# Moving the streaming x-tile loads from the sync engine's DMA queue to the scalar engine's queue

A Trainium2 kernel in raw Bass, reviewed for correctness before it was run.

## The reference

~~~python
import numpy as np
import jax
import jax.numpy as jnp
def _softmax(x, axis=-1):
    return jax.nn.softmax(x, axis=axis)
def _gelu(x):
    return jax.nn.gelu(x, approximate=True)
def _silu(x):
    return jax.nn.silu(x)
def _sigmoid(x):
    return jax.nn.sigmoid(x)
def _layernorm(x, axis=-1, eps=1e-05):
    m = jnp.mean(x, axis=axis, keepdims=True)
    v = jnp.var(x, axis=axis, keepdims=True)
    return (x - m) / jnp.sqrt(v + eps)
def _scatter_add(tgt, idx, src, axis=0):
    return tgt.at[idx].add(src)
def _segment_sum(src, seg, n):
    return jax.ops.segment_sum(src, seg, n)
kernel_name = 'mk_gnn_resnorm_d1_gnn_r64_60270e'
def setup_inputs(seed: int=0):
    np.random.seed(seed)
    _w = jnp.asarray
    def _rec_inputs():
        import jax
        import jax.numpy as jnp
        _gk = jax.random.key(seed)
        x = -0.000202 + 1 * jax.random.normal(jax.random.fold_in(_gk, 1), (50000, 128), jnp.float32)
        src = jax.random.randint(jax.random.fold_in(_gk, 2), (12500,), 0, 50000, jnp.int32)
        dst = jnp.minimum((50000 * jax.random.uniform(jax.random.fold_in(_gk, 3), (12500,)) ** 2.0).astype(jnp.int32), 49999)
        _o = jnp.argsort(dst, stable=True)
        src = src[_o]
        dst = dst[_o]
        edge_attr_128 = -5.16925e-05 + 1.00005 * jax.random.normal(jax.random.fold_in(_gk, 11), (12500, 128), jnp.float32)
        return (x, src, dst, edge_attr_128)
    x, src, dst, edge_attr_128 = _rec_inputs()
    def _L0_gnn_setup():
        import jax, jax.numpy as jnp
        import numpy as np
        N_NODES = 50000
        N_EDGES = 12500
        X_DIM = 128
        HID = 128
        IN_CH = X_DIM + HID
        OUT_CH = 128
        key = jax.random.key(seed)
        ks = jax.random.split(key, 10)
        x = jax.random.normal(ks[0], (N_NODES, X_DIM), dtype=jnp.float32)
        edge_index = jax.random.randint(ks[1], (2, N_EDGES), 0, N_NODES, dtype=jnp.int64)
        edge_attr = jax.random.normal(ks[2], (N_EDGES, HID), dtype=jnp.float32)
        def lin(k, fan_in, fan_out):
            k1, k2 = jax.random.split(k)
            bound = 1.0 / np.sqrt(fan_in)
            W = jax.random.uniform(k1, (fan_in, fan_out), minval=-bound, maxval=bound, dtype=jnp.float32)
            b = jax.random.uniform(k2, (fan_out,), minval=-bound, maxval=bound, dtype=jnp.float32)
            return (W, b)
        W0, b0 = lin(ks[3], IN_CH, HID)
        W2, b2 = lin(ks[4], HID, HID)
        W3, b3 = lin(ks[5], HID, OUT_CH)
        return {'x': x, 'edge_index': edge_index, 'edge_attr': edge_attr, 'W0': W0, 'b0': b0, 'W2': W2, 'b2': b2, 'W3': W3, 'b3': b3}
    _L0_gnn_all = _L0_gnn_setup()
    _L0_gnn_in = {k: v for k, v in _L0_gnn_all.items() if k in ('W0', 'b0', 'W2', 'b2', 'W3', 'b3')}
    del _L0_gnn_all
    return {'x': x, 'src': src, 'dst': dst, 'edge_attr_128': edge_attr_128, 'L0_gnn_W0': _L0_gnn_in['W0'], 'L0_gnn_b0': _L0_gnn_in['b0'], 'L0_gnn_W2': _L0_gnn_in['W2'], 'L0_gnn_b2': _L0_gnn_in['b2'], 'L0_gnn_W3': _L0_gnn_in['W3'], 'L0_gnn_b3': _L0_gnn_in['b3']}
def reference(x, src, dst, edge_attr_128, L0_gnn_W0, L0_gnn_b0, L0_gnn_W2, L0_gnn_b2, L0_gnn_W3, L0_gnn_b3):
    import jax
    import jax.numpy as jnp
    def _L0_gnn_ref(x, edge_index, edge_attr, W0, b0, W2, b2, W3, b3):
        import jax, jax.numpy as jnp
        import numpy as np
        N_NODES = 50000
        N_EDGES = 12500
        X_DIM = 128
        HID = 128
        IN_CH = X_DIM + HID
        OUT_CH = 128
        edge_sum = jax.ops.segment_sum(edge_attr, edge_index[0], num_segments=x.shape[0])
        inputs = jnp.concatenate([x, edge_sum], axis=1)
        h = jax.nn.elu(inputs @ W0 + b0)
        h = jax.nn.elu(h @ W2 + b2)
        out = h @ W3 + b3
        return out
    edge_index = jnp.stack([src, dst])
    x = _layernorm(x + _L0_gnn_ref(x, edge_index, edge_attr_128, L0_gnn_W0, L0_gnn_b0, L0_gnn_W2, L0_gnn_b2, L0_gnn_W3, L0_gnn_b3), axis=-1)
    return x
_drawn_inputs = setup_inputs
def setup_inputs(seed=0):
    import zlib
    import numpy as np
    out = dict(_drawn_inputs(seed))
    spreads = {}
    factors = {'L0_gnn_b0': 5.114}
    for name, (base, spread) in spreads.items():
        noise = np.random.default_rng([zlib.crc32(name.encode()), seed]).standard_normal(out[name].shape)
        drawn = base * np.exp(spread * noise) if base else spread * noise
        out[name] = jnp.asarray(drawn.astype(out[name].dtype))
    for name, factor in factors.items():
        out[name] = (out[name] * factor).astype(out[name].dtype)
    return out
~~~

## The kernel before

This version passed the check below.

Parts that the change does not touch are left out, as marked.

~~~python
from contextlib import ExitStack
import concourse.bass as bass
from concourse import mybir
ALU = mybir.AluOpType
ACT = mybir.ActivationFunctionType
AX_X = mybir.AxisListType.X
F32 = mybir.dt.float32
BF16 = mybir.dt.bfloat16
I32 = mybir.dt.int32
P = 128
J = 4
EPS = 1e-5
SKIP = 65536.0
ID_BITS = 14
KEY_MASK = 65535
SIGN = 31
TOP = 2 ** 30
PAD = 2.0 ** 127
def gnn_resnorm(nc, x, src, attr, W0, b0, W2, b2, W3, b3, x_items, pairs, word_rows, key_rows, out):
    N, F = x.shape
    E = src.shape[0]
    EP = 125
    EC = E // EP
    assert F == P and E == EP * EC and EC % J == 0 and EC <= P
    assert N <= KEY_MASK and N < SKIP and E <= 2 ** ID_BITS and E < P * P
    ROWS = J * P
    COLS = J * EP
    ND = -(-N // ROWS)
    NE = EC // J
    WORD_ROWS = -(-E // P)
    ROW_BITS = 9
    assert ROWS == 1 << ROW_BITS
    SLOTS = 4
    SUM_SLOTS = 3
    AHEAD = 3
    Z = 3
    H = 3
    X = 7
    ROOT_SLOTS = 2
    DENSE_BETWEEN = 2
    DENSE_AFTER = 2
    ITEMS = [("dense", d) for d in range(ND - DENSE_BETWEEN * (NE - 1) - DENSE_AFTER)]
# ... lines 43 to 46 left out
    LAST = len(ITEMS)
    ITEMS.append(("last", 0))
    ITEMS += [("dense", d) for d in range(ND - DENSE_AFTER, ND)]
    NI = len(ITEMS)
    DENSE_AT = [c for c in range(NI) if ITEMS[c][0] == "dense"]
    EDGE_AT = [c for c in range(NI) if ITEMS[c][0] == "edge"]
    assert [ITEMS[c][1] for c in DENSE_AT] == list(range(ND)) and [ITEMS[c][1] for c in EDGE_AT] == list(range(NE))
    ALONE = 6
    ROOTS = [(c, c + 1) for c in range(0, NI - ALONE, 2)] + [(c,) for c in range(NI - ALONE, NI)]
    ROOT_OF = [r for r in range(len(ROOTS)) for c in ROOTS[r]]
    assert [c for items in ROOTS for c in items] == list(range(NI))
    LOG = 7
# ... lines 59 to 62 left out
    GROUP = 4
    GROUPS = [first[n:n + GROUP] for n in range(0, len(first), GROUP)]
    TURNED = []
# ... lines 66 to 71 left out
    DONE = [1]
    for group in GROUPS:
        DONE.append(DONE[-1] + len(group))
    NET_AT = [1]
    for group in GROUPS:
        NET_AT.append((NET_AT[-1] + len(group)) % 2)
    OUT_STEP = [c + 7 if len(ROOTS[ROOT_OF[c]]) == 2 else c + 6 for c in range(NI)]
    SORT_AT = 1
    KEY_AT = SORT_AT + len(GROUPS)
    TURN_AT = KEY_AT + 3
    SHIFT_AT = KEY_AT
    MASK_LEAD = 3
    PAIR_X = {2 + 3 * g // 2: g for g in range(NE)}
    PAIR_ATTR = {2 + g: g for g in range(NE)}
    SUM_LEAD = 2
    SUM_AT = [EDGE_AT[g] - SUM_LEAD - (g == NE - 1) for g in range(NE)]
    SUMS = {SUM_AT[g]: g for g in range(NE)}
    END_AT = SUM_AT[-1] + 1
    STEPS_END = NI + 7
    FUSED_FROM = 8
    FUSED_TO = TURN_AT + 6
    WARM_UP = 6
    PROMPT = min(d for d in range(ND) if OUT_STEP[DENSE_AT[d]] > DENSE_AT[ND - 1 - AHEAD])
    assert max(PAIR_X) + 4 < min(SUMS) and TURN_AT + 4 < min(SUMS) - MASK_LEAD
    assert SUM_AT[-1] > EDGE_AT[-2] - 1 and END_AT + 2 == EDGE_AT[-1] and EDGE_AT[-1] + 1 == LAST
    with ExitStack() as ctx:
        def sb(name, shape, dt=F32):
            return ctx.enter_context(nc.sbuf_tensor(name, shape, dt))
        def psum(name):
            return ctx.enter_context(nc.psum_tensor(name, [P, J * P], F32))
        def sem(name):
            return ctx.enter_context(nc.semaphore(name))
# ... lines 104 to 182 left out
        end_sumT = sb("end_sumT", [P, EC])
        x_sb = sb("x_sb", [P, SLOTS, J * P])
        xT = sb("xT", [P, X, J * P])
        e1 = sb("e1", [P, 2, J * P])
# ... lines 187 to 225 left out
        ends_ready = sem("ends_ready")
        same_ready = sem("same_ready")
        same_free = sem("same_free")
        sum_ready = sem("sum_ready")
        parts_ready = sem("parts_ready")
        last_ready = sem("last_ready")
        last_turned = sem("last_turned")
        last_sum_ready = sem("last_sum_ready")
        end_sum_mm = sem("end_sum_mm")
        end_sum_ready = sem("end_sum_ready")
        x_end_loaded = sem("x_end_loaded")
        turn_ready = sem("turn_ready")
        xT_ready = sem("xT_ready")
        edge_xT_ready = sem("edge_xT_ready")
        l1_ready = sem("l1_ready")
        exp1_ready = sem("exp1_ready")
        min1_ready = sem("min1_ready")
        h1_ready = sem("h1_ready")
        l2_ready = sem("l2_ready")
        exp2_ready = sem("exp2_ready")
        min2_ready = sem("min2_ready")
        h2_ready = sem("h2_ready")
        z_ready = sem("z_ready")
        z_seeded = sem("z_seeded")
        means_ready = sem("means_ready")
        shift_split = sem("shift_split")
        shift_turned = sem("shift_turned")
        shift_ready = sem("shift_ready")
        ssq_ready = sem("ssq_ready")
        log_ready = sem("log_ready")
        seed_ready = sem("seed_ready")
        newton_step = sem("newton_step")
        rstd_ready = sem("rstd_ready")
        o_ready = sem("o_ready")
        keyB_loaded = [sem(f"keyB_loaded{k}") for k in range(SLOTS)]
        x_fetched = [sem(f"x_fetched{k}") for k in range(SLOTS)]
        x_paired = [sem(f"x_paired{k}") for k in range(SLOTS)]
        attr_paired = sem("attr_paired")
        pair_got = [sem(f"pair_got{k}") for k in range(SLOTS)]
        dense_out = sem("dense_out")
        x_loaded = [sem(f"x_loaded{k}") for k in range(SLOTS)]
        stored = [sem(f"stored{k}") for k in range(SLOTS)]
        scattered = sem("scattered")
        scatter_on = sem("scatter_on")
        def at_least(eng, semaphore, value):
            if value > 0:
                eng.wait_ge(semaphore, value)
        def got(g):
            return 16 * J * (g // SLOTS + 1)
        def is_dense(c):
            return ITEMS[c][0] == "dense"
        def item_in(c):
            return 0 <= c < NI
        def blocks(c):
            return 1 if c == LAST else J
        def rows(c):
            return P if is_dense(c) else EC if c == LAST else EP
        def cols(c):
            return blocks(c) * rows(c)
        def root_cols(r):
            return (P, 2 * J) if len(ROOTS[r]) == 2 else (rows(ROOTS[r][0]), blocks(ROOTS[r][0]))
        def root_at(c):
            return J * ROOTS[ROOT_OF[c]].index(c)
        def fused(s):
            return FUSED_FROM <= s < KEY_AT and s % 2 == 0 or KEY_AT <= s < FUSED_TO
        def spared(s):
            return s < KEY_AT and not fused(s)
        def below_count(c):
            return sum(spared(n + 1) for n in range(c + 1))
        def run(parts, beside):
            beside = list(beside)
            for part in parts:
                part()
                if beside:
                    beside.pop(0)()
            for part in beside:
                part()
        block = ctx.enter_context(nc.Block())
        @block.sync
        def _(sp):
            sp.dma_start(src_i[0:EP, :], src.rearrange("(p c) -> p c", p=EP)).then_inc(src_loaded, 16)
            sp.dma_start(w0x[:], W0[0:P, :]).then_inc(w0x_loaded, 16)
            for k, b in enumerate((b0, b2, b3)):
                sp.dma_start(b_in[:, k:k + 1], b.rearrange("(p a) -> p a", a=1)).then_inc(b_loaded, 16)
            def rows_of(ap, d):
                first = N - ROWS if d == ND - 1 else d * ROWS
                return ap[first:first + ROWS, :].rearrange("(p j) f -> p (j f)", p=P)
            def load(d):
                if d >= SLOTS:
                    sp.wait_ge(xT_ready, d - SLOTS + 1)
                sp.dma_start(x_sb[:, d % SLOTS, :], x_items[d * P:(d + 1) * P, :]).then_inc(x_loaded[d % SLOTS], 16)
            def store(d):
                sp.wait_ge(o_ready, DENSE_AT[d] + 1)
                if d == ND - 1:
                    sp.wait_ge(stored[(d - 1) % SLOTS], 16 * ((d - 1) // SLOTS + 1))
                sp.dma_start(rows_of(out, d), o_sb[:, d % SLOTS, :]).then_inc(stored[d % SLOTS], 16)
            def confirm(d):
                sp.wait_ge(stored[d % SLOTS], 16 * (d // SLOTS + 1))
                sp.sem_inc(dense_out, 1)
                confirmed[0] = d
            confirmed = [-1]
            def pair_x(g):
                k = g % SLOTS
                sp.wait_ge(x_fetched[k], 16 * J * (g // SLOTS + 1))
                sp.dma_start(pairs.rearrange("(p c) f -> p c f", p=EP)[:, J * g:J * g + J, 0:P],
                             x_early[0:EP, k, :, :]).then_inc(x_paired[k], 16)
            def pair_attr(g):
                last = min(E, ROWS * (g + 1))
                sp.dma_start(pairs[ROWS * g:last, P:2 * P], attr[ROWS * g:last, :]).then_inc(attr_paired, 16)
            def load_keys(g):
                k = g % SLOTS
                at_least(sp, same_ready, J * (g - SLOTS + 1))
                sp.dma_start(keyB[:, k, :],
                             key_rows[g * COLS:g * COLS + COLS].rearrange("(a e) -> a e", a=1).to_broadcast([P, COLS]))\
                    .then_inc(keyB_loaded[k], 16)
            for c in range(1, AHEAD):
                load(c)
            sp.dma_start(w0e[:], W0[P:2 * P, :]).then_inc(w0e_loaded, 16)
            for c in range(STEPS_END):
                if c == KEY_AT:
                    sp.wait_ge(net_done, DONE[-1])
                    sp.dma_start(word_rows.rearrange("(c e) -> c e", e=P), net[0:WORD_ROWS, NET_AT[-1], :]).then_inc(words_stored, 16)
                if c == KEY_AT + 1:
                    sp.wait_ge(words_stored, 16)
                    sp.dma_start(words[0:EC, :], word_rows[0:E].rearrange("(c e) -> c e", e=EP)).then_inc(words_loaded, 16)
                if item_in(c) and is_dense(c) and ITEMS[c][1] + AHEAD < ND:
                    load(ITEMS[c][1] + AHEAD)
                if item_in(c - 7) and is_dense(c - 7):
                    d = ITEMS[c - 7][1]
                    store(d)
                    if d >= PROMPT:
                        while confirmed[0] < d:
                            confirm(confirmed[0] + 1)
                    elif d >= 2:
                        confirm(d - 2)
                if c in PAIR_ATTR:
                    pair_attr(PAIR_ATTR[c])
                if c in PAIR_X:
                    pair_x(PAIR_X[c])
                if c == TURN_AT + 1:
                    sp.wait_ge(keyA_ready, 1)
                    sp.dma_start(key_rows.rearrange("(c e) -> c e", e=EP), keyA[0:EC, :]).then_inc(keys_stored, 16)
                if c == TURN_AT + 3:
                    sp.wait_ge(keys_stored, 16)
                    for g in range(SLOTS):
                        load_keys(g)
                if c in SUMS and SUMS[c] + SLOTS < NE:
                    load_keys(SUMS[c] + SLOTS)
        @block.gpsimd
        def _(pool):
            nc.gpsimd.iota(diff_i[:], pattern=[[1, P]], base=0, channel_multiplier=-1).then_inc(consts_made, 1)
            nc.gpsimd.iota(prow_i[:], pattern=[[0, 1]], base=0, channel_multiplier=1).then_inc(consts_made, 1)
            nc.gpsimd.iota(edge_id[0:EP, :], pattern=[[1, EC]], base=0, channel_multiplier=EC)\
                .then_inc(consts_made, 1)
            nc.gpsimd.iota(word_i[:], pattern=[[1, P]], base=0, channel_multiplier=P).then_inc(consts_made, 1)
            nc.gpsimd.memset(ones_row[:], 1.0).then_inc(consts_made, 1)
            def fetch_x(g):
                k = g % SLOTS
                at_least(pool, x_paired[k], 16 * (g // SLOTS))
                for j in range(J):
                    nc.gpsimd.indirect_dma_start(
                        out=x_early[0:EP, k, j, :], out_offset=None, in_=x[:, :],
                        in_offset=bass.IndirectOffsetOnAxis(ap=src_i[0:EP, J * g + j:J * g + j + 1], axis=0),
                    ).then_inc(x_fetched[k], 16)
            def gather(g):
                k = g % SLOTS
                if g >= SLOTS:
                    pool.wait_ge(pair_got[k], got(g - SLOTS))
                for c in range(J * g, J * g + J):
                    nc.gpsimd.indirect_dma_start(
                        out=pair_edge[0:EP, c, :], out_offset=None, in_=pairs[:, :],
                        in_offset=bass.IndirectOffsetOnAxis(ap=edge_i[0:EP, c:c + 1], axis=0),
                    ).then_inc(pair_got[k], 16)
            def may_scatter(c):
                need = pool.value_load(dense_need[0:1, c:c + 1], min_val=1, max_val=ND)
                pool.wait_ge(dense_out, need)
                pool.sem_inc(scatter_on, 1)
            def scatter_out(g):
                pool.wait_ge(o_ready, EDGE_AT[g] + 1)
                for c in range(J * g, J * g + J):
                    if g >= NE - 2:
                        may_scatter(c)
                    elif c == J * g:
                        may_scatter(J * g + J - 1)
                    nc.gpsimd.indirect_dma_start(
                        out=out[:, :], out_offset=bass.IndirectOffsetOnAxis(ap=target_i[0:EP, c:c + 1], axis=0),
                        in_=pair_edge[0:EP, c, 0:P], in_offset=None, bounds_check=N - 1, oob_is_err=False,
                    ).then_inc(scattered, 16)
            pool.wait_ge(src_loaded, 16)
            for g in range(NE):
                fetch_x(g)
            for k in range(SLOTS):
                pool.wait_ge(x_paired[k], 16 * len(range(k, NE, SLOTS)))
            pool.wait_ge(attr_paired, 16 * NE)
            pool.wait_ge(edge_ready, 1)
            for g in range(NE):
                gather(g)
            pool.wait_ge(ends_ready, 1)
            nc.gpsimd.indirect_dma_start(
                out=x_end[0:EC, :], out_offset=None, in_=x[:, :],
                in_offset=bass.IndirectOffsetOnAxis(ap=end_i[0:EC, 0:1], axis=0),
            ).then_inc(x_end_loaded, 16)
            pool.wait_ge(target_ready, 1)
            for g in range(NE):
                scatter_out(g)
            pool.wait_ge(dense_out, ND)
            pool.wait_ge(o_ready, LAST + 1)
            nc.gpsimd.indirect_dma_start(
                out=out[:, :], out_offset=bass.IndirectOffsetOnAxis(ap=end_i[0:EC, 1:2], axis=0),
                in_=x_end[0:EC, :], in_offset=None, bounds_check=N - 1, oob_is_err=False,
            ).then_inc(scattered, 16)
            pool.wait_ge(scattered, 16 * (EC + 1))
        @block.tensor
        def _(pe):
            T = nc.tensor
# ... lines 441 to 506 left out
            def layer1(s, c):
                n = cols(c)
                d = ITEMS[c][1]
                if is_dense(c):
                    pe.wait_ge(x_loaded[d % SLOTS], 16 * (d // SLOTS + 1))
                    x_in = x_sb[:, d % SLOTS, :]
                else:
                    pe.wait_ge(edge_xT_ready, NE + 1 if c == LAST else d + 1)
                    x_in = xT[:, c % X, 0:n]
                at_least(pe, h1_ready, c - 1)
                ps = l1_ps[c % 2][:, 0:n]
                alone = is_dense(c) and not fused(s)
                mm = T.matmul(ps, w0x[:], x_in, start=True, stop=alone)
                if alone:
                    mm.then_inc(l1_ready, 1)
                elif is_dense(c):
                    add_bias(ps, n, l1_ready)
                elif c == LAST:
# ... lines 525 to 551 left out
            def layer3(c):
                q = rows(c)
                pe.wait_ge(h2_ready, c + 1)
                if is_dense(c):
                    pe.wait_ge(xT_ready, ITEMS[c][1] + 1)
                at_least(pe, o_ready, c - Z + 1)
                if ITEMS[c][0] == "edge":
# ... lines 559 to 569 left out
            for c in range(STEPS_END):
# ... lines 571 to 575 left out
                parts = []
                if item_in(c - 1):
                    parts.append(lambda: layer1(c, c - 1))
                if item_in(c + 1) and not is_dense(c + 1):
                    parts.append(lambda: turn(c + 1))
                if item_in(c - 3):
                    parts.append(lambda: layer2(c - 3))
                if item_in(c - 5):
                    parts.append(lambda: layer3(c - 5))
                beside = []
                if c == 1:
                    beside = [bias2_product]
                elif c == 2:
                    beside = [bias_x_products, lambda: None, bias1_product]
                elif c == 5:
                    beside = [lambda: None, turn_b0]
                elif c - SORT_AT in TURNED:
                    beside = [lambda: None, lambda: None, lambda: turn_net(TURNED.index(c - SORT_AT))]
                elif c == TURN_AT:
                    beside = [lambda: None, lambda: None, turn_words]
                elif c == TURN_AT + 1:
                    beside = [lambda: None, lambda: None, row_keys]
                elif c == TURN_AT + 3:
                    beside = [lambda: None, lambda: None, turn_target]
                elif c == TURN_AT + 4:
                    beside = [lambda: None, lambda: None, turn_shift]
                elif c in SUMS:
                    beside = sums(SUMS[c])
                elif c == END_AT:
                    beside = [lambda: None, turn_last]
                elif c == EDGE_AT[-1] - 1:
                    beside = [lambda: None, lambda: None, lambda: None, end_sums]
                run(parts, beside)
        @block.scalar
        def _(act):
            A = nc.scalar
            def copy_sums(g):
                n = COLS
                act.wait_ge(same_free, J * (g + 1))
                at_least(act, l1_ready, EDGE_AT[g - SUM_SLOTS] + 1 if g >= SUM_SLOTS else 0)
                at_least(act, parts_ready, g - SUM_SLOTS + 1)
                A.copy(sumT[:, g % SUM_SLOTS, 0:n], side_ps[:, 0:n]).then_inc(sum_ready, 1)
            def turned(c):
                n = cols(c)
                if is_dense(c):
                    d = ITEMS[c][1]
                    act.wait_ge(x_loaded[d % SLOTS], 16 * (d // SLOTS + 1))
                    if c == 0:
                        act.wait_ge(bias_x_ready, 1)
                    turned_x = x_sb[:, d % SLOTS, :]
                else:
                    act.wait_ge(turn_ready, NE + 1 if c == LAST else ITEMS[c][1] + 1)
                    turned_x = side_ps[:, 0:n]
                A.activation(xT[:, c % X, 0:n], turned_x, ACT.Identity, bias=bias_x[:, 0:1])\
                    .then_inc(xT_ready if is_dense(c) else edge_xT_ready, 1)
            def exp(c, ps, ready, bias, e, done):
                n = cols(c)
                act.wait_ge(ready, c + 1)
                A.activation(e[:, c % 2, 0:n], ps[:, 0:n], ACT.Exp, bias=bias[:, 0:1]).then_inc(done, 1)
            def below(c, ps):
                act.wait_ge(l1_ready, c + 1)
                A.activation(e1[:, c % 2, :], ps[:, :], ACT.Relu, bias=neg_b0[:, 0:1], scale=-1.0).then_inc(below_ready, 1)
            def exp_below(c):
                act.wait_ge(below_ready, below_count(c))
                A.activation(e1[:, c % 2, :], e1[:, c % 2, :], ACT.Exp, scale=-1.0).then_inc(exp1_ready, 1)
            def seed_z(c):
                g = ITEMS[c][1]
                act.wait_ge(means_ready, g + 1)
                act.wait_ge(o_ready, c - Z + 1)
                for j in range(J):
                    t = A.activation(z_ps[c % Z][0:EP, j * P:(j + 1) * P], pair_edge[0:EP, J * g + j, 0:P], ACT.Identity,
                                     bias=neg_mean[0:EP, g % 2, j:j + 1])
                t.then_inc(z_seeded, 1)
            def squares(c):
                q = rows(c)
                b = blocks(c)
                r = ROOT_OF[c]
                at = root_at(c)
                act.wait_ge(z_ready, c + 1)
                if len(ROOTS[r]) == 1:
                    act.wait_ge(rstd_ready, r - ROOT_SLOTS + 1)
                for j in range(b):
                    t = A.activation(sq[0:q, c % 2, j, :], z_ps[c % Z][0:q, j * P:(j + 1) * P], ACT.Square,
                                     scale=float(P) ** -0.5, accum_out=ssq[0:q, r % ROOT_SLOTS, at + j:at + j + 1])
                t.then_inc(ssq_ready, 1)
                if c == ROOTS[r][-1]:
                    q, n = root_cols(r)
                    y = seed[0:q, r % ROOT_SLOTS, 0:n]
                    act.wait_ge(ssq_ready, c + 1)
                    A.activation(y, ssq[0:q, r % ROOT_SLOTS, 0:n], ACT.Ln, bias=eps[0:q, 0:1]).then_inc(log_ready, 1)
                    act.wait_ge(log_ready, r + 1)
                    A.activation(y, y, ACT.Exp, scale=-0.5).then_inc(seed_ready, 1)
            act.dma_start(x_sb[:, 0, :], x_items[0:P, :]).then_inc(x_loaded[0], 16)
            act.dma_start(w2[:], W2[:, :]).then_inc(w2_loaded, 16)
            act.dma_start(w3[:], W3[:, :]).then_inc(w3_loaded, 16)
            A.preload_act_table_set("natural_log_exp_and_others")
            act.wait_ge(b_loaded, 16 * 3)
            for c in range(STEPS_END):
                if c == 2:
                    act.wait_ge(bias2_ready, 1)
                if c == 1:
                    act.wait_ge(neg_b0_ready, 1)
                if c == EDGE_AT[0] + 1:
                    act.wait_ge(bias_rows_ready, 1)
                parts = []
                if item_in(c - 1):
                    bias = bias1 if not is_dense(c - 1) else minus_one if fused(c) else b_in
                    if spared(c):
                        parts.append(lambda: below(c - 1, l1_ps[(c - 1) % 2]))
                    else:
                        parts.append(lambda: exp(c - 1, l1_ps[(c - 1) % 2], l1_ready, bias, e1, exp1_ready))
                copies = [] if c == 1 else [0, 1] if c == 2 else [c - 1] if item_in(c - 1) and is_dense(c - 1) else []
                if item_in(c + 1) and not is_dense(c + 1):
                    copies.append(c + 1)
                for n in copies:
                    parts.append(lambda n=n: turned(n))
                if item_in(c - 1) and spared(c):
                    parts.append(lambda: exp_below(c - 1))
                if item_in(c - 3):
                    parts.append(lambda: exp(c - 3, l2_ps[(c - 3) % 2], l2_ready, bias2, e2, exp2_ready))
                if c in SUMS:
                    parts.append(lambda: copy_sums(SUMS[c]))
                if item_in(c - 4) and ITEMS[c - 4][0] == "edge":
                    parts.append(lambda: seed_z(c - 4))
                if item_in(c - 5):
                    parts.append(lambda: squares(c - 5))
                run(parts, [])
        @block.vector
        def _(dve):
            chain = [0]
            def link(ins):
                chain[0] += 1
                ins.then_inc(dve_chain, 1)
                dve.wait_ge(dve_chain, chain[0])
            V = nc.vector
            def constants():
                V.memset(zeros[:], 0.0)
                V.memset(minus_one[:], -1.0).then_inc(zeros_made, 1)
                V.memset(eps[:], EPS)
                V.memset(ssq[:], 1.0)
                V.memset(net[:, 0, :], PAD)
                dve.wait_ge(consts_made, 2)
                V.tensor_copy(prow_f[:], prow_i[:])
                link(V.tensor_copy(diff[:], diff_i[:]))
                V.tensor_scalar(ident[:], diff[:], 0.0, None, ALU.is_equal)
                link(V.tensor_scalar(center[:], diff[:], 0.0, -1.0 / P, ALU.is_equal, ALU.add))
            def row_constants():
                V.memset(dup[:], 0.0)
                V.tensor_scalar(next_row[:], diff[:], 1.0, None, ALU.is_equal)
                V.tensor_scalar(first_row[:], zeros[:], prow_f[:, 0:1], 0.0, ALU.add, ALU.is_equal)
                V.tensor_scalar(last_row[:], zeros[:], prow_f[:, 0:1], float(EP - 1), ALU.add, ALU.is_equal)
            def center_w3():
                dve.wait_ge(w3_loaded, 16)
                link(V.reduce_sum(w3_sum[:], w3[:], AX_X))
                link(V.tensor_scalar(w3_mean[:], w3_sum[:], 1.0 / P, None, ALU.mult))
                V.tensor_scalar(w3c[:], w3[:], w3_mean[:, 0:1], None, ALU.subtract).then_inc(w3c_ready, 1)
            def make_neg_b0():
                dve.wait_ge(b_loaded, 16 * 3)
                V.tensor_scalar(neg_b0[:], b_in[:, 0:1], -1.0, None, ALU.mult).then_inc(neg_b0_ready, 1)
                V.tensor_scalar(b0_plus[:], b_in[:, 0:1], 1.0, None, ALU.add)
                link(V.tensor_scalar(bias_rest[:], b_in[:, 0:1], 1.0, None, ALU.add))
            def make_bias2():
                dve.wait_ge(setup_mm, 1)
                link(V.tensor_scalar(bias2[:], z_ps[0][:, 0:1], b_in[:, 1:2], None, ALU.add))
                V.tensor_scalar(neg_bias2[:], bias2[:], -1.0, None, ALU.mult).then_inc(bias2_ready, 1)
            def make_bias_x():
                dve.wait_ge(setup_mm, 2)
                V.tensor_copy(bias_x[:], z_ps[1][:, 0:1]).then_inc(bias_x_ready, 1)
            def split_b0(part):
                link(V.tensor_copy(bias_low[:], bias_rest[:]))
                if part < 2:
                    link(V.tensor_copy(bias_parts[:, part:part + 1], bias_low[:]))
                    link(V.tensor_tensor(bias_rest[:], bias_rest[:], bias_parts[:, part:part + 1], ALU.subtract))
                else:
                    V.tensor_copy(bias_parts[:, part:part + 1], bias_low[:]).then_inc(parts_split, 1)
            def split_shift(part):
                if part == 0:
                    link(V.tensor_copy(shift_rest[:], bias_x[:]))
                link(V.tensor_copy(shift_low[:], shift_rest[:]))
                if part < 2:
                    link(V.tensor_copy(shift_parts[:, part:part + 1], shift_low[:]))
                    link(V.tensor_tensor(shift_rest[:], shift_rest[:], shift_parts[:, part:part + 1], ALU.subtract))
                else:
                    V.tensor_copy(shift_parts[:, part:part + 1], shift_low[:]).then_inc(shift_split, 1)
            def keep_shift():
                dve.wait_ge(shift_turned, 1)
                V.tensor_copy(shift_rows[0:3, :, :], side_ps[0:3, 0:P].rearrange("p (j f) -> p j f", j=1).to_broadcast([3, J, P]))\
                    .then_inc(shift_ready, 1)
            def make_bias1():
                dve.wait_ge(setup_mm, 3)
                link(V.tensor_tensor(bias1[:], b_in[:, 0:1], z_ps[2][:, 0:1], ALU.subtract))
                V.tensor_scalar(neg_bias1[:], bias1[:], -1.0, None, ALU.mult)
                V.tensor_copy(bias_rows[0:3, :], z_ps[2][0:3, P:2 * P]).then_inc(bias_rows_ready, 1)
            def pack():
                dve.wait_ge(consts_made, 4)
                V.tensor_scalar(word_half[:], word_i[:], 1, None, ALU.logical_shift_right)
                V.tensor_scalar(flips[:, LOG, :], word_i[:], LOG - 1, SIGN, ALU.logical_shift_right, ALU.logical_shift_left)
                V.tensor_scalar(flips[:, LOG + 1, :], word_i[:], 1, SIGN, ALU.logical_shift_right, ALU.logical_shift_left)
                V.tensor_scalar(edge_id[0:EP, :], edge_id[0:EP, :], TOP, None, ALU.bitwise_or)
                dve.wait_ge(src_loaded, 16)
                link(V.tensor_scalar(src_high[0:EP, :], src_i[0:EP, :], ID_BITS, None, ALU.logical_shift_left))
                V.tensor_tensor(word_half[:], word_i[:], word_half[:], ALU.bitwise_xor)
                link(V.tensor_tensor(net[0:EP, 0, 0:EC].bitcast(I32), src_high[0:EP, :], edge_id[0:EP, :],
                                     ALU.bitwise_or))
                V.tensor_tensor(net[:, 1, :].bitcast(I32), net[:, 0, :].bitcast(I32), flips[:, LOG + 1, :], ALU.bitwise_xor)\
                    .then_inc(net_done, 1)
            def make_flips():
                for k in range(LOG):
                    last = V.tensor_scalar(flips[:, k, :], word_half[:], k, SIGN, ALU.logical_shift_right, ALU.logical_shift_left)
                link(last)
            def sort_group(n):
                half = [NET_AT[n]]
                done = [DONE[n]]
                def one(m):
                    op, k, d = GROUPS[n][m]
                    to = net[:, 1 - half[0], :]
                    if m == 0 and n in TURNED:
                        t = TURNED.index(n)
                        dve.wait_ge(net_turned, t + 1)
# ... lines 795 to 846 left out
            def run_ends():
# ... lines 848 to 853 left out
                V.tensor_copy(end_i[0:EC, 1:2], end_target[0:EC, :])
                V.tensor_scalar(all_need[0:1, :], ends[0:1, :], float(N - ROWS), float(ND), ALU.is_ge, ALU.mult)
                link(V.tensor_copy(dense_need[0:1, :], ends[0:1, :]))
                link(V.tensor_scalar(dense_need[0:1, :], dense_need[0:1, :], ROW_BITS, None, ALU.logical_shift_right))
                link(V.tensor_scalar(dense_need[0:1, :], dense_need[0:1, :], 1, ND, ALU.add, ALU.min))
                V.tensor_tensor(dense_need[0:1, :], dense_need[0:1, :], all_need[0:1, :], ALU.max).then_inc(ends_ready, 1)
            def keep_target():
# ... lines 861 to 944 left out
            for c in range(STEPS_END):
                def first_layer():
                    if item_in(c - 1):
                        bias, neg_bias = (b_in, neg_b0) if is_dense(c - 1) else (bias1, neg_bias1)
                        if spared(c):
                            elu_above(c - 1, l1_ps[(c - 1) % 2])
                        else:
                            elu(fused(c), c - 1, l1_ps[(c - 1) % 2], bias, neg_bias, e1, exp1_ready, min1_ready, h1, h1_ready)
                def second_layer():
                    if item_in(c - 3):
                        elu(False, c - 3, l2_ps[(c - 3) % 2], bias2, neg_bias2, e2, exp2_ready, min2_ready, h2, h2_ready)
                def scale():
                    if item_in(c - 6) and ROOTS[ROOT_OF[c - 6]][1:] == (c - 6,):
                        root(ROOT_OF[c - 6])
                def output():
# ... lines 960 to 985 left out
                parts = [scale, first_layer, output, second_layer]
                if item_in(c - 4) and ITEMS[c - 4][0] == "edge":
                    parts = [scale, output, first_layer, second_layer]
                    beside = [lambda: None] + list(beside)
# ... lines 990 to 997 left out
                run(parts, beside)
                if item_in(c - 3) and ITEMS[c - 3][0] == "edge":
                    take_means(ITEMS[c - 3][1])
                if c in SUMS:
                    keep_parts(SUMS[c])
_INS = ['x', 'src', 'edge_attr_128', 'L0_gnn_W0', 'L0_gnn_b0', 'L0_gnn_W2', 'L0_gnn_b2', 'L0_gnn_W3', 'L0_gnn_b3']
def kernel(**inputs):
# ... lines 1005 to 1010 left out
    for name in _INS:
        a = _np.ascontiguousarray(inputs[name])
        arrays[f"in_{name}_dram"] = a
        args.append(nc.dram_tensor(f"in_{name}_dram", a.shape, _mybir.dt.from_np(a.dtype), kind="ExternalInput").ap())
# ... lines 1015 to 1018 left out
    x_items = nc.dram_tensor("x_items_dram", turned.shape, _mybir.dt.from_np(turned.dtype), kind="ExternalInput").ap()
    edges = inputs['src'].shape[0]
    pairs = nc.dram_tensor("pairs_dram", (edges, 2 * P), _mybir.dt.float32, kind="Internal").ap()
    word_rows = nc.dram_tensor("word_rows_dram", (-(-edges // P) * P,), _mybir.dt.float32, kind="Internal").ap()
    key_rows = nc.dram_tensor("key_rows_dram", (edges,), _mybir.dt.float32, kind="Internal").ap()
    out = nc.dram_tensor("out_0_dram", inputs['x'].shape, _mybir.dt.float32, kind="ExternalOutput").ap()
    gnn_resnorm(nc, *args, x_items, pairs, word_rows, key_rows, out)
    r = _run(nc, [arrays], core_ids=[0])
    return r.results[0]["out_0_dram"]
~~~

## The change

The prefetch of dense x tiles into the four slots of `x_sb` is issued by the scalar engine instead of the sync engine. The scalar engine already produces `xT_ready`, the signal that frees a slot, and it already issued the first tile's load. The sync queue keeps the two early loads, the output stores and the edge traffic, so its waits for stores no longer stand in front of x loads. Each load is issued at the end of a scalar-engine step and keeps its prefetch distance of three tiles.

~~~diff
--- before.py
+++ after.py
@@ -309,12 +309,8 @@
                 sp.dma_start(b_in[:, k:k + 1], b.rearrange("(p a) -> p a", a=1)).then_inc(b_loaded, 16)
             def rows_of(ap, d):
                 first = N - ROWS if d == ND - 1 else d * ROWS
                 return ap[first:first + ROWS, :].rearrange("(p j) f -> p (j f)", p=P)
-            def load(d):
-                if d >= SLOTS:
-                    sp.wait_ge(xT_ready, d - SLOTS + 1)
-                sp.dma_start(x_sb[:, d % SLOTS, :], x_items[d * P:(d + 1) * P, :]).then_inc(x_loaded[d % SLOTS], 16)
             def store(d):
                 sp.wait_ge(o_ready, DENSE_AT[d] + 1)
                 if d == ND - 1:
                     sp.wait_ge(stored[(d - 1) % SLOTS], 16 * ((d - 1) // SLOTS + 1))
@@ -337,20 +333,18 @@
                 at_least(sp, same_ready, J * (g - SLOTS + 1))
                 sp.dma_start(keyB[:, k, :],
                              key_rows[g * COLS:g * COLS + COLS].rearrange("(a e) -> a e", a=1).to_broadcast([P, COLS]))\
                     .then_inc(keyB_loaded[k], 16)
-            for c in range(1, AHEAD):
-                load(c)
+            for d in range(1, AHEAD):
+                sp.dma_start(x_sb[:, d % SLOTS, :], x_items[d * P:(d + 1) * P, :]).then_inc(x_loaded[d % SLOTS], 16)
             sp.dma_start(w0e[:], W0[P:2 * P, :]).then_inc(w0e_loaded, 16)
             for c in range(STEPS_END):
                 if c == KEY_AT:
                     sp.wait_ge(net_done, DONE[-1])
                     sp.dma_start(word_rows.rearrange("(c e) -> c e", e=P), net[0:WORD_ROWS, NET_AT[-1], :]).then_inc(words_stored, 16)
                 if c == KEY_AT + 1:
                     sp.wait_ge(words_stored, 16)
                     sp.dma_start(words[0:EC, :], word_rows[0:E].rearrange("(c e) -> c e", e=EP)).then_inc(words_loaded, 16)
-                if item_in(c) and is_dense(c) and ITEMS[c][1] + AHEAD < ND:
-                    load(ITEMS[c][1] + AHEAD)
                 if item_in(c - 7) and is_dense(c - 7):
                     d = ITEMS[c - 7][1]
                     store(d)
                     if d >= PROMPT:
@@ -664,9 +658,13 @@
                     act.wait_ge(ssq_ready, c + 1)
                     A.activation(y, ssq[0:q, r % ROOT_SLOTS, 0:n], ACT.Ln, bias=eps[0:q, 0:1]).then_inc(log_ready, 1)
                     act.wait_ge(log_ready, r + 1)
                     A.activation(y, y, ACT.Exp, scale=-0.5).then_inc(seed_ready, 1)
-            act.dma_start(x_sb[:, 0, :], x_items[0:P, :]).then_inc(x_loaded[0], 16)
+            def load(d):
+                if d >= SLOTS:
+                    act.wait_ge(xT_ready, d - SLOTS + 1)
+                act.dma_start(x_sb[:, d % SLOTS, :], x_items[d * P:(d + 1) * P, :]).then_inc(x_loaded[d % SLOTS], 16)
+            load(0)
             act.dma_start(w2[:], W2[:, :]).then_inc(w2_loaded, 16)
             act.dma_start(w3[:], W3[:, :]).then_inc(w3_loaded, 16)
             A.preload_act_table_set("natural_log_exp_and_others")
             act.wait_ge(b_loaded, 16 * 3)
@@ -699,8 +697,10 @@
                     parts.append(lambda: seed_z(c - 4))
                 if item_in(c - 5):
                     parts.append(lambda: squares(c - 5))
                 run(parts, [])
+                if item_in(c) and is_dense(c) and ITEMS[c][1] + AHEAD < ND:
+                    load(ITEMS[c][1] + AHEAD)
         @block.vector
         def _(dve):
             chain = [0]
             def link(ins):
~~~

## The check

The check is the build for the chip, then a run in the instruction-level simulator with its race detector on. The run must end, and the outputs must be finite and agree with the reference within bounds. The ways it can end:

A. it passes
B. a data race: two accesses to the same memory (SBUF, PSUM or DRAM) that nothing orders, a PSUM bank conflict among them
C. a semaphore race: a wait that different increments can meet, or an increment or clear that is not ordered with a wait and can change what the wait sees
D. deadlock or hang: instructions wait on each other for ever, whether the build finds the cycle, the simulator stops, or the run times out
E. NaN or inf turns up in an output or on the way
F. wrong values: finite, but they differ from the reference by more than the check allows
G. a read of memory that was never written or still holds another tile's data, or an access out of bounds
H. the build refuses the kernel: no space, an operand or instruction that the hardware rules do not allow, or a check of the builder such as low-precision accumulation
I. the chip stops the program with an error

## The review, before the run

The riskiest part is the move of a wait onto the engine that produces the awaited signal. On SP, `wait_ge(xT_ready, d - SLOTS + 1)` was a cross-engine wait. On ACT it is a wait on ACT's own increments, so every needed `turned` must come earlier in ACT's program.

**Who increments xT_ready.** In the code shown, only `turned(c)` does: `.then_inc(xT_ready if is_dense(c) else edge_xT_ready, 1)`. ACT's list covers every dense item exactly once: `[] if c == 1 else [0, 1] if c == 2 else [c - 1]`. The omitted stretches of the PE and DVE blocks would have no reason to add to this count, since layer3 waits for exactly `ITEMS[c][1] + 1`.

**Trip by trip on ACT.**
- ND = ceil(50000/512) = 98, EC = 100 and NE = 25, so the first 98 - 48 - 2 = 48 items are dense.
- Before the loop, `load(0)` does not wait.
- c = 0: `copies` is empty, then `load(3)`. Since 3 < SLOTS = 4, there is no wait.
- c = 1: `spared(1)` is true, so the parts are `below(0)` and `exp_below(0)`, and `copies` is `[]`. At the end of the step, item 1 is dense with d = 1, so `load(4)` runs. It executes `act.wait_ge(xT_ready, 4 - 4 + 1)`, which needs 1.
- c = 2: `turned(0)` and `turned(1)` would make the first two increments.

At the end of step 1, xT_ready is 0. The only instruction that raises it comes later in the same in-order stream, so ACT waits for itself.

In the old code SP waited here while ACT went on to step 2, so the delayed first copy did no harm. That delay leaves room for `bias_x_ready`.

**What follows.** `exp(0, l2_ps…)` at ACT step 3 never runs. DVE's second layer then lacks `exp2_ready`, PE's layer3 lacks `h2_ready`, and no `o_ready` arrives. SP stops in `store(0)` at step 7, and Pool never sees `attr_paired` reach 16 * NE. No path releases ACT.

**Later trips.** At c = 2, `load(5)` needs 2, and both copies are in that step. For c >= 3, a dense item d' loads d' + 3 and needs xT_ready >= d'. All earlier dense items have been turned by then, edge stretches included. Only step 1 is out of order.

**Slot reuse in x_sb.** PE reads `x_sb` in layer1 and ACT reads it in `turned`. For each item, ACT waits on `l1_ready` in `exp` or `below` before it issues `turned`, so xT_ready also implies that PE's read is over. The explicit wait covers ACT's own pipelined read. Safe.

**x_loaded counts.** There is still one semaphore per slot and 16 per load. Load d + 4 waits for the consumers of load d, so two loads of one slot never overlap. Tiles 1 and 2 stay on SP, and tiles 0 and 3 onward are on ACT. No tile is loaded twice or left out (the last is d' = 94, giving 97). Safe.

**Two issuing queues.** Per the Trainium skill's DMA page (DMA: Bandwidth & Descriptors), ACT and SP issue to the same SDMA engines, and ordering comes only from completion semaphores. Those semaphores are present. ACT-issued DMA is legal, as `w2` and `w3` already show.

**Shapes and dtypes.** The `x_items` slice and the destination are unchanged. No arithmetic changes, so numerics and finiteness are untouched.

**Races before the stop.** The `load(3)` destination slot is fresh, and nothing else new touches memory before the block.

The place that deserves the least trust is `load(ITEMS[c][1] + AHEAD)` at the end of ACT's step 1, set against `[] if c == 1`.

Chances: A 2%, B 1%, C 1%, D 94%, E 0.3%, F 0.5%, G 0.5%, H 0.5%, I 0.2%.

Forecast: D.

## The result

The version deadlocked.

~~~text
DeadlockException: Deadlock detected!
simulate(): machine quiescent with 25 timeline(s) still parked — deadlock:
  core 0 I-1943: parked on DeviceAcquire { device: Engine { engine: PE, component: WAIT_STAGE }, role: OTHER, parts: DeviceParts { mask: 65535, mode: 0 } }
  core 0 I-1943: parked on SemWait { wait: SyncWait { sync_type: semaphore, id: 147, ant_name: Some("h1_ready"), wait_mode: sem_ge_imm, wait_value: Some(2), wait_reg: None }, receive_overhead_ns: 29 }
  core 0 I-1945: parked on DeviceAcquire { device: Engine { engine: PE, component: WAIT_STAGE }, role: OTHER, parts: DeviceParts { mask: 65535, mode: 0 } }
  core 0 I-1947: parked on DeviceAcquire { device: Engine { engine: PE, component: WAIT_STAGE }, role: OTHER, parts: DeviceParts { mask: 65535, mode: 0 } }
  core 0 I-4518: parked on SemWait { wait: SyncWait { sync_type: semaphore, id: 142, ant_name: Some("xT_ready"), wait_mode: sem_ge_imm, wait_value: Some(1), wait_reg: None }, receive_overhead_ns: 4 }
  core 0 I-6694: parked on SemWait { wait: SyncWait { sync_type: semaphore, id: 145, ant_name: Some("exp1_ready"), wait_mode: sem_ge_imm, wait_value: Some(2), wait_reg: None }, receive_overhead_ns: 7 }
  core 0 I-6696: parked on DeviceAcquire { device: Engine { engine: DVE, component: WAIT_STAGE }, role: OTHER, parts: DeviceParts { mask: 65535, mode: 0 } }
  core 0 I-6697: parked on DeviceAcquire { device: Engine { engine: DVE, component: WAIT_STAGE }, role: OTHER, parts: DeviceParts { mask: 65535, mode: 0 } }
  core 0 I-6699: parked on DeviceAcquire { device: Engine { engine: DVE, component: WAIT_STAGE }, role: OTHER, parts: DeviceParts { mask: 65535, mode: 0 } }
  core 0 I-6700: parked on DeviceAcquire { device: Engine { engine: DVE, component: WAIT_STAGE }, role: OTHER, parts: DeviceParts { mask: 65535, mode: 0 } }
  core 0 I-6702: parked on DeviceAcquire { device: Engine { engine: DVE, component: WAIT_STAGE }, role: OTHER, parts: DeviceParts { mask: 65535, mode: 0 } }
  core 0 I-6703: parked on DeviceAcquire { device: Engine { engine: DVE, component: WAIT_STAGE }, role: OTHER, parts: DeviceParts { mask: 65535, mode: 0 } }
  core 0 I-6704: parked on DeviceAcquire { device: Engine { engine: DVE, component: WAIT_STAGE }, role: OTHER, parts: DeviceParts { mask: 65535, mode: 0 } }
  core 0 I-6706: parked on DeviceAcquire { device: Engine { engine: DVE, component: WAIT_STAGE }, role: OTHER, parts: DeviceParts { mask: 65535, mode: 0 } }
  core 0 I-6713: parked on DeviceAcquire { device: Engine { engine: DVE, component: ISSUE
~~~

## The repair

A later version passed the same check. Against the failing version:

~~~diff
--- before.py
+++ after.py
@@ -689,23 +689,23 @@
                     parts.append(lambda n=n: turned(n))
                 if item_in(c - 1) and spared(c):
                     parts.append(lambda: exp_below(c - 1))
                 if item_in(c - 3):
                     parts.append(lambda: exp(c - 3, l2_ps[(c - 3) % 2], l2_ready, bias2, e2, exp2_ready))
                 if c in SUMS:
                     parts.append(lambda: copy_sums(SUMS[c]))
                 if item_in(c - 4) and ITEMS[c - 4][0] == "edge":
                     parts.append(lambda: seed_z(c - 4))
+                if 1 <= c and item_in(c - 1) and is_dense(c - 1) and ITEMS[c - 1][1] + AHEAD < ND:
+                    parts.append(lambda: load(ITEMS[c - 1][1] + AHEAD))
                 if item_in(c - 5):
                     parts.append(lambda: squares(c - 5))
                 run(parts, [])
-                if item_in(c) and is_dense(c) and ITEMS[c][1] + AHEAD < ND:
-                    load(ITEMS[c][1] + AHEAD)
         @block.vector
         def _(dve):
             chain = [0]
             def link(ins):
                 chain[0] += 1
                 ins.then_inc(dve_chain, 1)
                 dve.wait_ge(dve_chain, chain[0])
             V = nc.vector
             def constants():
~~~

## Which parts matter

Each of these was run through the same check:

- only the part of the repair at lines 698 to 698 (from `if item_in(c - 5):`) of the failing version: failed with a data race ("RaceCondition: Single-core race (core 0) / WRITE(x_sb) without proper synchronization with prior op WRITE(x_sb) that updates x_loaded3 to 16, but this WRITE only waited on x_loaded3 >= 0. Both are SDMA packets (numbered per (queue, engine) ring, over the whole run, in the order their producers registered them): prior is packets on HWDGE queue of Activation (qActDynamicHW) engines 0,1,2,3,4,5,6,7,8,9,10,11,12,13,14,15 (#3 on engine 0); current is packets on HWDGE queue of Activation (qActDynamicHW) engines 0,1,2,3,4,5,6,7,8,9,10,11,12,13,14,15 (#4 on engi")
- only the part of the repair at lines 701 to 702 (from `if item_in(c) and is_dense(c) and ITEMS[c][1] + AHEAD < ND:`) of the failing version: deadlocked, as before

## Why

**The fault.** The change puts `act.wait_ge(xT_ready, d - SLOTS + 1)` on ACT, the engine that raises `xT_ready`. ACT runs its stream in order, so the increments a load waits for must stand earlier in that stream. In one trip they do not.

ACT's code order, from the printed lines:

1. Before the loop, `load(0)` does not wait.
2. Step 0: `copies` is empty. The trailing `load(ITEMS[c][1] + AHEAD)` is `load(3)`, and 3 < SLOTS, so there is no wait.
3. Step 1: `below(0)` and `exp_below(0)` run. `copies` is `[]` because of `[] if c == 1 else [0, 1] if c == 2`. The trailing call is then `load(4)`, which waits for xT_ready >= 4 - 4 + 1 = 1.
4. Step 2: `below(1)`, `turned(0)`, `turned(1)`, `exp_below(1)`.

The waiter is `load(4)` at the end of step 1. The increment it needs comes from `turned(0)` in step 2, behind it in the same stream. ACT therefore waits for itself. In the old code SP held this wait and ACT was free to reach step 2.

**The message.** I-4518 is parked on `xT_ready` with value 1. PE's `layer3` of item 0 also asks for 1, but it comes behind the `h1_ready` wait at which PE is parked. The instruction number lies between those of PE and DVE, as the order of the blocks would give for ACT.

The second increment of `exp1_ready` is `exp_below(1)` in ACT's step 2, so the wait for `exp1_ready` >= 2 cannot pass. `h1_ready` then stays below 2. `layer1` of item 3 asks for 2 through `at_least(pe, h1_ready, c - 1)`. Part of the PE block is left out, so which PE call I-1943 belongs to is not certain.

For c >= 2 the failing placement is in order. `load(5)` at step 2 needs 2 and both copies precede it. A later dense item d loads d + 3 and needs d, which `turned` has produced by then.

**The repair.** It is a move in two halves.

- The added part loads for item c - 1, after the `turned` parts of step c. Step 1 gives `load(3)` without a wait. Step 2 gives `load(4)`, which needs 1, behind `turned(0)` and `turned(1)`. From step 2 on, item d's load needs xT_ready >= d, and ACT has already issued d + 1 copies.
- The deleted part removes the trailing call.

This cures the order. The slot wait is kept and nothing is silenced.

**The part runs.** Neither half passes alone.

- With the addition only, tile 3 is loaded twice: by the trailing call of step 0 and by the new part of step 1, neither with a wait. That is the reported write on `x_sb` with `x_loaded3`. Counting from zero, ACT's DMAs are `load(0)`, `w2`, `w3`, `load(3)`, `load(3)`, which matches #3 and #4.
- With the deletion only, the run deadlocked. By the code the reason is then a different one: nothing loads tile 3 or later, so `x_loaded[3]` never rises. The tool text of that run is not printed.

The `1 <= c` test adds nothing to `item_in(c - 1)`.

**Not settled.** No run shows whether the place before `squares` matters. Keeping the call at the end of the step but indexing item c - 1 should also be in order (not run). Another untried choice is to leave only the call of step 1 until after step 2's copies (not run).

## On a chip

The fault would hang a chip as well: ACT would stand at a semaphore wait whose increment lies behind it in its own stream, until the execute times out. This rests on the code order and on the Trainium skill's page "Debugging Trainium Hangs", which names an unsatisfiable set of semaphore waits as a cause of hangs; no chip run is shown.

## The review in hindsight

The review named the cause, the trip and the letter. The deciding step was to write out ACT's program step by step with numbers. It set `act.wait_ge(xT_ready, 4 - 4 + 1)` at the end of step 1 against `[] if c == 1`, and noted that the first increments come in step 2. It also closed the later trips correctly by the code; no run tests that placement past step 1.

Its account of what follows is less exact. It says "`exp(0, l2_ps…)` at ACT step 3 never runs" and builds the chain from the second layer: `exp2_ready`, then `h2_ready`. The run shows DVE and PE stopping earlier, on `exp1_ready` >= 2 and `h1_ready` >= 2. The printed step 2 of ACT holds `exp_below(1)`, which gives the second `exp1_ready` increment, so the first layer of item 1 is already starved.

Its line on Pool and `attr_paired` is true but also late. SP stops before `pair_x(4)` at step 8, so by the code Pool already stops in `fetch_x(8)` on `x_paired[0]`. The printed tool text is cut off and does not show that. None of this affects the forecast.

## What to carry to other kernels

When a wait moves to another engine, check whether that engine also makes the awaited increments. If it does, every increment the wait needs from that engine must stand earlier in that engine's own program, so list both in order for each kind of trip, the first ones included, where special cases such as an empty step or a doubled step shift the count. When the cure is to move a call, remove the old one in the same edit: here the new call alone raced by loading one tile twice, and the removal alone deadlocked.
